# A change to a kernel

A Trainium2 kernel in Tile. Each change is traced through the code before it is run; then its result is given, and at the end why.

## The kernel

This version passes the check below. Parts that the changes do not touch are left out, as marked.

~~~python
import math
from contextlib import ExitStack
from itertools import zip_longest
import concourse.bass as bass
import concourse.tile as tile
from concourse import mybir
from concourse._compat import with_exitstack
F32 = mybir.dt.float32
BF16 = mybir.dt.bfloat16
I32 = mybir.dt.int32
AF = mybir.ActivationFunctionType
ALU = mybir.AluOpType
AX = mybir.AxisListType
PSUM = bass.MemoryType.PSUM
N, E, D, H, FE = 3125, 100000, 256, 8, 64
HD = D // H
P, T = 125, 25
ET = E // P
G = 8
# ... lines 20 to 23 left out
SKIP = 1.0e6
# ... lines 25 to 27 left out
NE, FF = 8, 1024
CAP = math.ceil(1.25 * N / NE)
DG = D + NE
KSEL = N // 2 - 1
NG, NR, KB = 40, 4, 5
GT = NR * KB
RUN = KB * P
# ... lines 35 to 44 left out
def indirect(idx):
    return bass.IndirectOffsetOnAxis(ap=idx, axis=0)
class Rows:
# ... lines 48 to 50 left out
    def __getitem__(self, at):
        p, t, d = at
        if isinstance(t, slice):
            assert t.start // 10 == (t.stop - 1) // 10
            return self.tiles[t.start // 10][p, slice(t.start % 10, t.start % 10 + t.stop - t.start), d]
# ... lines 56 to 62 left out
def kernel_body(ctx: ExitStack, tc: tile.TileContext, a, out):
# ... lines 64 to 70 left out
    moe_in = dram("moe_in", (NE * CAP, D + 2))
# ... lines 72 to 85 left out
    def evac(o, i, scale=1.0):
# ... lines 87 to 89 left out
        else:
            nc.scalar.activation(o, i, AF.Copy, scale=scale)
# ... lines 92 to 95 left out
    jp = const.tile([128, 128], I32, name="jp")
# ... lines 97 to 120 left out
    for h in range(4):
        s = slice(h * HD, (h + 1) * HD)
# ... lines 123 to 128 left out
    trip = keep.tile([1, 1], I32, name="trip")
    flag = keep.tile([1, 1], I32, name="flag")
    def move(engine, dst, src):
        for r in (slice(0, P // 16 * 16), slice(P // 16 * 16, P)):
# ... lines 133 to 221 left out
    WHOLE = [x1.tile([128, KB, 2 * D + H + 1], F32, name=f"KV{i}") for i in range(3)]
# ... lines 223 to 226 left out
    all_srcs = edges.tile([128, NG * GT], I32, name="srcs")
    nc.gpsimd.memset(all_srcs[96:], 0)
    srcs = all_srcs[:P]
    dl = edges.tile([P, NG * GT], F32, name="dl")
# ... lines 231 to 244 left out
    with tc.tile_pool(name="a1", bufs=1) as a1, tc.tile_pool(name="a2", bufs=2) as a2, \
            tc.tile_pool(name="a3", bufs=1) as a3, tc.tile_pool(name="a4", bufs=2) as a4, \
            tc.tile_pool(name="pa", bufs=1, space=PSUM) as pa:
# ... lines 248 to 261 left out
        for g in range(0, T, 5):
            xn = a2.tile([P, 5, D], F32, name="xn")
            mv, rs = layernorm(a2, xn, X[:, g:g + 5, :], "ln0")
            nc.scalar.activation(mean0[:, g:g + 5], mv[:, :, 0], AF.Copy)
            nc.vector.reciprocal(std[:, g:g + 5], rs)
            nc.scalar.activation(std[:, g:g + 5], std[:, g:g + 5], AF.Copy, bias=1.0)
            for i in range(5):
                nc.gpsimd.tensor_add(X[:, g + i, :], X[:, g + i, :], xn[:, i, :])
            transpose_tokens(pa, xT[:, :, g:g + 5, :], xn)
# ... lines 271 to 274 left out
        def tables():
            with tc.tile_pool(name="c0", bufs=1) as c0:
                RP, RA = NG * NR // 2, 2 * KB
                flat = "(p j) -> p j"
                sr = c0.tile([RP, 2 * RUN], I32, name="sr")
                nc.sync.dma_start(sr, a["src"].rearrange(flat, p=RP))
                dr = c0.tile([RP, 2 * RUN], I32, name="dr")
                nc.sync.dma_start(dr, a["dst"].rearrange(flat, p=RP))
                with tc.tile_pool(name="c1", bufs=1) as c1:
                    nxt = c1.tile([RP, 2 * RUN], I32, name="nxt")
# ... lines 285 to 312 left out
                    nc.scalar.activation(db, df.rearrange("p a e -> p (a e)"), AF.Copy)
                    yield
                    nc.scalar.dma_start(dl_tab.rearrange(flat, p=RP), db)
                    for o, i in ((srcs, sf), (dl, df.rearrange("p a (k e) -> p (a k) e", e=P))):
                        o = o.rearrange("p (q a) -> p q a", a=RA)
                        for a0 in range(0, RA, KB):
                            ps = pa.tile([128, 512], F32, name="prep", bufs=2)[:P, :KB * RP].rearrange("p (k q) -> p k q", k=KB)
                            for k in range(KB):
                                nc.tensor.transpose(ps[:, k, :], i[:, a0 + k, :], ident[:RP, :RP])
                                yield
                            nc.vector.tensor_copy(o[:, :, a0:a0 + KB], ps.rearrange("p k q -> p q k"))
# ... lines 324 to 351 left out
                    for c in range(NR):
                        s = slice(c * W, (c + 1) * W)
# ... lines 354 to 373 left out
                with tc.tile_pool(name="c2", bufs=1) as c2:
# ... lines 375 to 382 left out
                    qi = c2.tile(whole, I32, name="eqi")
# ... lines 384 to 398 left out
                    nc.scalar.activation(rec[:, :, 0], q, AF.Copy)
# ... lines 400 to 414 left out
                    nc.vector.memset(none, -SKIP)
# ... lines 416 to 425 left out
                    for k0 in range(0, NCW, 128):
# ... lines 427 to 435 left out
                        at = c2.tile([128, 1], I32, name="found_i", bufs=2)
# ... lines 437 to 439 left out
                        nc.gpsimd.indirect_dma_start(out=we[:nk].rearrange("p e c -> p (e c)"), out_offset=None, in_=flat_tab,
                                                     in_offset=indirect(at[:nk, 0:1]))
# ... lines 442 to 487 left out
        for t in range(T):
# ... lines 489 to 499 left out
            nc.scalar.activation(q, ps[:P, :D], AF.Copy, scale=1.0 / math.sqrt(HD))
            q3 = a2.tile([P, 3, D], BF16, name="q3", bufs=3)
            for i in range(3):
                nc.scalar.activation(q3[:, i, :], q, AF.Copy)
# ... lines 504 to 509 left out
        for x in (nc.gpsimd.memset(zero[:, :D + 1], 0.0), nc.gpsimd.memset(zero[:, D + 1:], SKIP)):
# ... lines 511 to 514 left out
        nc.gpsimd.dma_start(moe_in[:whole].rearrange("(p k) d -> p k d", p=128),
                            row(zero, [128, whole // 128, D + 2]))
        nc.gpsimd.dma_start(moe_in[whole:], zero[:NE * CAP - whole, :])
# ... lines 518 to 618 left out
    def onehot(pool, g):
        oh = pool.tile([P, GT, W], F32, name="oh")
        nc.vector.tensor_tensor(oh, col(dl[:, g * GT:(g + 1) * GT], [P, GT, W]), row(iota[:P, :W], [P, GT, W]),
                                ALU.is_equal)
        return oh
    def rows_at(pool, firsts, n, after):
        k = firsts.shape[1]
        at = pool.tile([1, k], I32, name=f"at{k}", bufs=4)
# ... lines 627 to 632 left out
    def to_window(pool, psum, seg, g, n, then=lambda i: i):
        u = pool.tile([128, n], F32, name="u")
        nc.scalar.activation(u, seg, AF.Copy)
# ... lines 636 to 640 left out
    with tc.tile_pool(name="l1", bufs=1) as l1, tc.tile_pool(name="l2", bufs=2) as l2, \
            tc.tile_pool(name="pl", bufs=1, space=PSUM) as pl:
# ... lines 643 to 653 left out
        WHOLE = WHOLE + [l1.tile([128, KB, 2 * D + H + 1], F32, name=f"KV{i}") for i in range(3, NKV)]
# ... lines 655 to 669 left out
        before = [None]
# ... lines 671 to 675 left out
        def load_features(g):
            for r in (slice(0, PF // 16 * 16), slice(PF // 16 * 16, PF)):
                nc.sync.dma_start(EF[g % 2][r, :FJ, :].rearrange("p j f -> p (j f)"), efv[r, g, :])
        def turn_features(g):
            efT = efTs[g] = l2.tile([128, PF, F2], F32, name="efT")
            for i0 in range(0, F2, 4):
                ni = min(4, F2 - i0)
                tps = pl.tile([128, 4, 128], F32, name="tr", bufs=2)
# ... lines 684 to 687 left out
                nc.scalar.activation(efT[:, :, i0:i0 + ni], tps[:, :ni, :PF].rearrange("f i p -> f p i"), AF.Copy)
        def hidden(g, k):
# ... lines 690 to 692 left out
            ps = pl.tile([128, 2, 512], F32, name="hidden")
            for s in range(2):
                f = slice(s * FE, (s + 1) * FE)
# ... lines 696 to 700 left out
        def score(g, b):
            i0, ni = SC[b]
            q = P // FJ
            sps = pl.tile([128, 3, P], F32, name="score")
            for c in range(2):
                for r in range(NR):
                    p0 = (r * KB + i0) * q
# ... lines 708 to 711 left out
        def turn_scores(g, b):
            i0, ni = SC[b]
            if b == 0:
                biases[g] = l2.tile([P, NR, KB, H], F32, name="bias")
            tps = pl.tile([128, 4, 128], F32, name="tr", bufs=2)
            for i in range(ni):
                pe(nc.tensor.transpose(tps[:P, i, :], scts[g, b][:, i, :], ident))
            nc.scalar.activation(biases[g][:, :, i0:i0 + ni, :].rearrange("p r i h -> p i r h"),
                                 tps[:P, :ni, :].rearrange("p i (r w) -> p i r w", w=W)[:, :, :, :H], AF.Copy)
        iotas = {}
        for part, n in (("hi", 2 * -(-HI // 2)), ("lo", LO)):
            iotas[part] = l1.tile([P, n], BF16, name="iota_" + part)
            nc.gpsimd.iota(iotas[part], pattern=[[1, n]], base=0, channel_multiplier=0, allow_small_or_imprecise_dtypes=True)
        bank = pl.tile([128, 512], F32, name="seg")
        seg, count = bank[:, :D + H + 1], bank[:HI, 384:384 + LO]
        def digits(g):
            ohs = []
            for part, op, by in (("hi", ALU.logical_shift_right, 6), ("lo", ALU.bitwise_and, LO - 1)):
                digit = l2.tile([P, GT], I32, name="digit")
                nc.vector.tensor_single_scalar(digit, srcs[:, g * GT:(g + 1) * GT], by, op=op)
                twice = l2.tile([P, GT, 2], BF16, name="twice")
                nc.vector.tensor_copy(twice, col(digit, [P, GT, 2]))
                ohs.append(l2.tile([P, GT, iotas[part].shape[1]], BF16, name="oh_" + part, bufs=1))
                one_hots(ohs[-1], iotas[part], twice)
# ... lines 736 to 738 left out
        def counts(ohs):
            for i in range(GT):
                pe(nc.tensor.matmul(count, ohs[0][:, i, :HI], ohs[1][:, i, :], start=i == 0, stop=i == GT - 1))
            nc.vector.tensor_add(deg, deg, count)
        outs = {}
        def turn_output(g):
            o = outs[g]
            tps = pl.tile([128, 2, 256], F32, name="tr", bufs=2)
# ... lines 747 to 749 left out
            nc.scalar.activation(outs[g], tps[:, :, :WG], AF.Copy)
        def project(g):
            oT = outs.pop(g)
            ps = pl.tile([128, 512], F32, name="tr", bufs=2)
# ... lines 754 to 756 left out
            nc.scalar.activation(ow[:, :DG], ps[:, :DG], AF.Copy)
            at = rows_at(l2, first[:1, g * NR:g * NR + 1], WG, ow[:1, :1])[0]
            nc.sync.dma_start(o_tab[at, :], ow[:, :D])
            nc.sync.dma_start(og_tab[at, :], ow[:, D:])
        ows = {}
        top = l1.tile([128, H], F32, name="top0")
        nc.vector.memset(top, NEG)
        last = None
        nkv = 0
        tops = []
        load_features(0)
        load_features(1)
        turn_features(0)
        for k in range(6):
            hidden(0, k)
        for b in range(2):
            score(0, b)
            turn_scores(0, b)
        turn_features(1)
        for g in range(NG):
            more = g + 1 < NG
            if g + 2 < NG:
                load_features(g + 2)
            oh = onehot(l2, g)
            dlb, q3 = DLB[g % 2], Q3[g % 2]
            at = rows_at(l2, first[:1, g * NR:(g + 1) * NR], W, tops[g - 2][:1, :1] if g > 1 else None)
            for k in range(NR):
                i, rows = k // 2, slice(k % 2 * WQ, k % 2 * WQ + W)
                nc.sync.dma_start(dlb[rows, i, :], rows_of(dl_tab[(g * NR + k) * RUN:(g * NR + k + 1) * RUN], W))
                nc.sync.dma_start(q3[rows, i].rearrange("p k d -> p (k d)"), q_tab[at[k], :])
            ohT = l2.tile([128, 2, RUN], BF16, name="ohT")
            nc.vector.tensor_scalar(ohT, dlb, nthq, None, op0=ALU.is_equal)
            ohs = digits(g)
            sc = l2.tile([P, GT, H], F32, name="sc")
            kvs = []
            for z in range(2):
                pair = []
                for r in range(2 * z, 2 * z + 2):
                    kv, whole = KV[nkv % NKV], WHOLE[nkv % NKV]
                    nkv += 1
                    pair.append(kv)
                    for i in range(KB):
                        e = g * GT + r * KB + i
                        nc.gpsimd.indirect_dma_start(out=whole[:, i, :2 * D], out_offset=None, in_=kv_tab,
                                                     in_offset=indirect(all_srcs[:, e:e + 1]))
                kvs += pair
                for u, i0 in enumerate(range(0, KB, 2)):
                    nt = min(2, KB - i0)
                    pss = [pl.tile([P, 2, D], F32, name="qe", bufs=2) for _ in pair]
                    for i in range(nt):
                        for k in range(3):
                            for r, ps in enumerate(pss):
                                w = slice(r * WQ, (r + 1) * WQ)
                                pe(nc.tensor.matmul(ps[:, i, :], ohT[w, z, (i0 + i) * P:(i0 + i + 1) * P], q3[w, z, k, :],
                                                    start=k == 0, stop=k == 2))
                    for kv, ps in zip(pair, pss):
                        nc.vector.tensor_mul(kv[:, i0:i0 + nt, :D], kv[:, i0:i0 + nt, :D], ps[:, :nt, :])
                    if more:
                        hidden(g + 1, 3 * z + u)
                if g:
                    (project if z else turn_output)(g - 1)
                if not more and z:
                    for i in range(0, T, 5):
                        move(nc.sync, X[:, i:i + 5, :], xrows[:, i:i + 5, :])
                for r, kv in enumerate(pair):
                    r0 = (2 * z + r) * KB
                    nc.vector.tensor_reduce(sc[:, r0:r0 + KB, :], kv[:, :, :D].rearrange("p g (h d) -> p g h d", d=HD),
                                            AX.X, ALU.add)
            nc.vector.tensor_add(sc, sc, biases[g].rearrange("p r i h -> p (r i) h"))
            mp = l2.tile([P, H], F32, name="mp")
            nc.vector.tensor_reduce(mp, sc.rearrange("p j h -> p h j"), AX.X, ALU.max)
            if more:
                score(g + 1, 0)
            counts(ohs)
            tps = pl.tile([128, 512], F32, name="tr", bufs=2)
            pe(nc.tensor.transpose(tps[:H, :P], mp, ident[:P, :P]))
            mh = l2.tile([H, 1], F32, name="mh")
            nc.vector.tensor_reduce(mh, tps[:H, :P], AX.X, ALU.max)
            if more:
                score(g + 1, 1)
            tps = pl.tile([128, 512], F32, name="tr", bufs=2)
            pe(nc.tensor.matmul(tps[:, :H], mh.to_broadcast([H, 128]), ident[:H, :H], start=True, stop=True))
            old, top = top, l2.tile([128, H], F32, name="top", bufs=4)
# ... lines 840 to 855 stand in the diff
                                            start=i == 0, stop=i == KB - 1))
            if g:
                cps = pl.tile([128, 512], F32, name="tr", bufs=2)
                pe(nc.tensor.matmul(cps[:1, :D + H + 1], sel[:, g - 1:g], last, start=True, stop=True))
                f = l2.tile([1, H], F32, name="f")
                nc.vector.tensor_sub(f, old[:1], top[:1])
                nc.scalar.activation(f, f, AF.Exp)
                car = l2.tile([1, D + H + 1], F32, name="car")
                nc.vector.tensor_tensor(car[:, :D].rearrange("p (h d) -> p h d", d=HD),
                                        cps[:1, :D].rearrange("p (h d) -> p h d", d=HD), col(f, [1, H, HD]), ALU.mult)
                nc.vector.tensor_mul(car[:, D:D + H], cps[:1, D:D + H], f)
                nc.vector.tensor_copy(car[:, D + H:], cps[:1, D + H:D + H + 1])
            if more:
                turn_scores(g + 1, 0)
                turn_scores(g + 1, 1)
            U = l2.tile([WG, D + H + 1], F32, name="U")
            nc.scalar.activation(U, to_window(l2, pl, seg, g, D + H + 1, pe), AF.Copy)
            if g + 2 < NG:
                turn_features(g + 2)
            if g:
                nc.vector.tensor_add(U[:1, :], U[:1, :], car)
            last = U
            den = U[:, D:D + H]
            low = l2.tile([WG, H], F32, name="low")
            nc.vector.tensor_scalar(low, den, LOWEST, U[:, D + H:], op0=ALU.is_lt, op1=ALU.mult)
            nc.vector.tensor_max(gap, gap, low)
            rd = l2.tile([WG, H], F32, name="rd")
            nc.vector.tensor_scalar_max(rd, den, TINY)
            nc.vector.reciprocal(rd, rd)
            o = outs[g] = l2.tile([WG, D], F32, name="o")
            nc.vector.tensor_tensor(o.rearrange("p (h d) -> p h d", d=HD),
                                    U[:, :D].rearrange("p (h d) -> p h d", d=HD), col(rd, [WG, H, HD]), ALU.mult)
            ows[g] = l2.tile([WG, DG + 1], F32, name="ow")
            nc.vector.tensor_scalar(ows[g][:, DG:], U[:, D + H:], 0.0, None, op0=ALU.is_gt)
        turn_output(NG - 1)
        project(NG - 1)
        nc.sync.dma_start(node_tab[2].rearrange("(p j) -> p j", j=LO), deg)
        nc.sync.dma_start(outdeg, node_tab[2, :N].rearrange("(p t) -> p t", t=T))
        many = l1.tile([HI, 1], F32, name="many")
        nc.vector.tensor_reduce(many, deg, AX.X, ALU.max)
        nc.vector.tensor_scalar(many, many, 256.0, None, op0=ALU.is_gt)
        nc.vector.tensor_max(bad[:HI], bad[:HI], many)
        wide = l1.tile([128, 1], F32, name="wide")
        nc.vector.tensor_reduce(wide, gap, AX.X, ALU.max)
        nc.vector.tensor_max(bad, bad, wide)
        tps = pl.tile([128, 512], F32, name="tr", bufs=2)
        nc.tensor.transpose(tps[:1, :128], bad, ident)
        worst = l1.tile([1, 1], F32, name="worst")
        nc.vector.tensor_reduce(worst, tps[:1, :128], AX.X, ALU.max)
        nc.vector.tensor_scalar(flag, worst, 0.0, None, op0=ALU.is_gt)
    def block_indices(pool, step):
        v = pool.tile([P, T], F32, name="v")
        nc.vector.tensor_scalar(v, nblk, step, None, op0=ALU.is_gt)
        b = pool.tile([P, T], F32, name="b")
        nc.vector.tensor_scalar(b, bstart, step, float(NBLK - 1), op0=ALU.add, op1=ALU.subtract)
        nc.vector.tensor_mul(b, b, v)
        bi = pool.tile([P, T], I32, name="bi")
        nc.vector.tensor_scalar_add(bi, b, float(NBLK - 1))
        return bi
    with tc.If(nc.values_load(flag[0:1, 0:1], min_val=0, max_val=1)):
        with tc.tile_pool(name="qp", bufs=1) as qp:
            Q = qp.tile([P, T, D], F32, name="Q")
            with tc.tile_pool(name="q3p", bufs=1) as q3p:
                qq = q3p.tile([P, T, 3, D], BF16, name="qq")
                nc.sync.dma_start(qq.rearrange("p t i d -> p t (i d)"),
                                  q_tab[:N].rearrange("(p t) c -> p t c", t=T))
                nc.vector.tensor_add(Q, qq[:, :, 0, :], qq[:, :, 1, :])
                nc.vector.tensor_add(Q, Q, qq[:, :, 2, :])
            with tc.tile_pool(name="ed", bufs=1) as ed:
                dsti = ed.tile([P, ET], I32, name="dsti")
                nc.sync.dma_start(dsti, a["dst"].rearrange("(p j) -> p j", j=ET))
                srci = ed.tile([P, ET], I32, name="srci")
                nc.sync.dma_start(srci, a["src"].rearrange("(p j) -> p j", j=ET))
                fill = ed.tile([128, 100, ROW], F32, name="fill")
                nc.gpsimd.memset(fill[:, :, :H], NEG)
                nc.gpsimd.memset(fill[:, :, H:], SKIP)
                nc.scalar.dma_start(rec_tab.rearrange("(p a r) c -> p a (r c)", p=128, r=100),
                                    fill.rearrange("p r c -> p (r c)")[:, None, :].to_broadcast([128, 10, 100 * ROW]))
                digit = ed.tile([P, ET], I32, name="digit")
                digits = {}
                for name, eids in (("d", dsti),):
                    for part, op, by in (("hi", ALU.logical_shift_right, 6), ("lo", ALU.bitwise_and, LO - 1)):
                        nc.vector.tensor_single_scalar(digit, eids, by, op=op)
                        f = ed.tile([P, ET], F32, name=name + part)
                        nc.vector.tensor_copy(f, digit)
                        digits[name + part] = f
# ... lines 942 to 954 left out
                with tc.tile_pool(name="b1", bufs=1) as b1, tc.tile_pool(name="b2", bufs=2) as b2, \
                        tc.tile_pool(name="pb", bufs=1, space=PSUM) as pb:
# ... lines 957 to 967 left out
                    nb_i = b1.tile([HI, LO], I32, name="nb_i")
# ... lines 969 to 995 left out
                    nbi2 = b1.tile([P, T], I32, name="nbi2")
# ... lines 997 to 1000 left out
                with tc.tile_pool(name="e1", bufs=1) as e1, tc.tile_pool(name="e2", bufs=2) as e2, \
                        tc.tile_pool(name="e3", bufs=3) as e3, tc.tile_pool(name="pe", bufs=1, space=PSUM) as pe:
# ... lines 1003 to 1012 left out
                    for j in range(0, ET, G):
# ... lines 1014 to 1028 left out
                        nc.scalar.activation(hiT, ops[:, :, :P], AF.Copy)
# ... lines 1030 to 1049 left out
                        place = e2.tile([P, G], I32, name="place")
# ... lines 1051 to 1056 left out
                        nc.scalar.activation(efT, tps, AF.Copy)
# ... lines 1058 to 1064 left out
                        sps = pe.tile([P, G, H], F32, name="score")
# ... lines 1066 to 1070 left out
                        for i in range(G):
                            s = nc.gpsimd.indirect_dma_start(out=rec_tab, out_offset=indirect(place[:, i:i + 1]),
                                                             in_=rec[:, i, :], in_offset=None)
                            tc.declare_no_dep(s.ins, group="places", reason="each edge has its own place")
                            tc.add_to_no_dep_group("places", s.ins)
            with tc.tile_pool(name="y1", bufs=1) as l1, tc.tile_pool(name="y2", bufs=2) as l2, \
                    tc.tile_pool(name="y3", bufs=3) as l3, tc.tile_pool(name="py", bufs=2, space=PSUM) as pl:
                acc = l1.tile([P, T, D], F32, name="acc")
                nc.gpsimd.memset(acc, 0.0)
                den = l1.tile([P, T, H], F32, name="den")
                nc.vector.memset(den, 0.0)
                mx = l1.tile([P, T, H], F32, name="mx")
                nc.vector.memset(mx, NEG)
                step = l1.tile([P, 1], F32, name="step")
                nc.vector.memset(step, 0.0)
                NB = 3
                KV = [l1.tile([P, G, 2 * D], F32, name=f"KV{i}") for i in range(NB)]
                for t in KV:
                    nc.vector.memset(t, 0.0)
                n = nc.values_load(trip, min_val=0, max_val=E)
                with tc.For_i(0, n, 1):
                    bi = block_indices(l2, step)
                    nc.vector.tensor_scalar_add(step, step, 1.0)
                    for t in range(T):
                        rec = l3.tile([P, G, ROW], F32, name="rec")
                        nc.gpsimd.indirect_dma_start(out=rec.rearrange("p g c -> p (g c)"), out_offset=None, in_=blk_tab,
                                                     in_offset=indirect(bi[:, t:t + 1]))
                        si = l3.tile([P, G], I32, name="si")
                        nc.vector.tensor_copy(si, rec[:, :, H])
                        kv = KV[t % NB]
                        for s in range(G):
                            nc.gpsimd.indirect_dma_start(out=kv[:, s, :], out_offset=None, in_=kv_tab,
                                                         in_offset=indirect(si[:, s:s + 1]), bounds_check=N - 1,
                                                         oob_is_err=False)
                        prod = l2.tile([P, G, D], F32, name="prod")
                        nc.vector.tensor_mul(prod, kv[:, :, :D], row(Q[:, t, :], [P, G, D]))
                        sc = l2.tile([P, G, H], F32, name="sc")
                        nc.vector.tensor_reduce(sc.rearrange("p g h -> p (g h)"),
                                                prod.rearrange("p g (h d) -> p (g h) d", d=HD), AX.X, ALU.add)
                        nc.vector.tensor_add(sc, sc, rec[:, :, :H])
                        m = l2.tile([P, H], F32, name="m")
                        nc.vector.tensor_reduce(m, sc.rearrange("p g h -> p h g"), AX.X, ALU.max)
                        nc.vector.tensor_max(m, m, mx[:, t, :])
                        old = l2.tile([P, H], F32, name="old")
                        nc.vector.tensor_sub(old, mx[:, t, :], m)
                        nc.scalar.activation(old, old, AF.Exp)
                        nc.vector.tensor_copy(mx[:, t, :], m)
                        nc.vector.tensor_sub(sc, sc, row(m, [P, G, H]))
                        ex = l2.tile([P, G, H], F32, name="ex")
                        nc.scalar.activation(ex, sc, AF.Exp)
                        es = l2.tile([P, H], F32, name="es")
                        nc.vector.tensor_reduce(es, ex.rearrange("p g h -> p h g"), AX.X, ALU.add)
                        nc.vector.tensor_mul(den[:, t, :], den[:, t, :], old)
                        nc.vector.tensor_add(den[:, t, :], den[:, t, :], es)
                        wv = l2.tile([P, G, D], F32, name="prod")
                        nc.vector.tensor_tensor(wv.rearrange("p g (h d) -> p g h d", d=HD),
                                                kv[:, :, D:].rearrange("p g (h d) -> p g h d", d=HD),
                                                ex[:, :, :, None].to_broadcast([P, G, H, HD]), ALU.mult)
                        ps = pl.tile([P, D], F32, name="ps")
                        mm(ps, [(ident[:P, :P], wv[:, s, :]) for s in range(G)])
                        at = acc[:, t, :].rearrange("p (h d) -> p h d", d=HD)
                        nc.vector.tensor_mul(at, at, col(old, [P, H, HD]))
                        nc.vector.tensor_add(acc[:, t, :], acc[:, t, :], ps)
                nc.vector.tensor_scalar_max(den, den, TINY)
                nc.vector.reciprocal(den, den)
                nc.vector.tensor_mul(den, den, col(hasin, [P, T, H]))
                orows, ogrows = (tab[:N].rearrange("(p t) c -> p t c", t=T) for tab in (o_tab, og_tab))
                for t in range(T):
                    o = l2.tile([P, D], F32, name="o")
                    nc.vector.tensor_tensor(o.rearrange("p (h d) -> p h d", d=HD),
                                            acc[:, t, :].rearrange("p (h d) -> p h d", d=HD),
                                            col(den[:, t, :], [P, H, HD]), ALU.mult)
                    oT = l2.tile([128, 2, P], F32, name="oT")
                    transpose_one(pl, oT, o)
                    ps = pl.tile([P, DG], F32, name="pw")
                    mm(ps, [(oT[:, k, :], wo[:, k, :]) for k in range(2)])
                    o = l2.tile([P, DG + 1], F32, name="ow")
                    nc.vector.tensor_copy(o[:, :DG], ps)
                    nc.vector.tensor_copy(o[:, DG:], hasin[:, t:t + 1])
                    nc.sync.dma_start(orows[:, t, :], o[:, :D])
# ... lines 1151 to 1157 stand in the diff
    win_rows = win_tab.rearrange("p (c j o) -> p c j o", c=2, o=2)
    values = g1.tile([128, T * CW], BF16, name="values")
    nc.gpsimd.iota(values, pattern=[[1, T * CW]], base=0, channel_multiplier=0,
                   allow_small_or_imprecise_dtypes=True)
    def build(b, adj, pool, psum, pe=lambda x: x, bufs=4):
        k0, k1 = b * CB // CW, min((b + 1) * CB // CW, NCW)
        ends_of = pool.tile([128, 2, CB // CW * CT, 2], BF16, name="ends_of")
        nc.sync.dma_start(ends_of[:, :, :(k1 - k0) * CT, :], win_rows[:, :, k0 * CT:k1 * CT, :])
        for k in range(k0, k1, 2):
            op = pool.tile([128, 2 * CT, P + 1], BF16, name="op", bufs=bufs)
            oc = pool.tile([128, 2 * CT, T * CW], BF16, name="oc", bufs=bufs)
            for c, oh in enumerate((op, oc)):
                one_hots(oh, values[:, :oh.shape[2]], ends_of[:, c, (k - k0) * CT:(k - k0 + 2) * CT, :])
            ps = psum.tile([P, 2, T * CW], F32, name="build", bufs=bufs)
            for j in range(2 * CT):
                pe(nc.tensor.matmul(ps[:, j // CT, :], op[:, j, :P], oc[:, j, :], start=j % CT == 0,
                                    stop=j % CT == CT - 1))
            at = (k * CW) % CB
            nc.scalar.activation(adj[:, :, at:at + 2 * CW].rearrange("p t (k d) -> p k t d", d=CW),
                                 ps.rearrange("p k (t d) -> p k t d", d=CW), AF.Copy)
            yield
    with_adj = ctx.enter_context(ExitStack())
    odd = with_adj.enter_context(tc.tile_pool(name="adj", bufs=1)).tile([P, T, CB], BF16, name="adj1")
    with tc.tile_pool(name="f1", bufs=1) as f1, tc.tile_pool(name="f2", bufs=2) as f2, \
            tc.tile_pool(name="pf", bufs=2, space=PSUM) as pf:
        orows, ogrows = (tab[:N].rearrange("(p t) c -> p t c", t=T) for tab in (o_tab, og_tab))
        for i, g in enumerate(range(0, T, 5)):
            move(nc.scalar if i % 2 else nc.sync, xn[:, g:g + 5, :], orows[:, g:g + 5, :])
        lgo = f1.tile([P, T, NE + 1], F32, name="lgo")
        nc.scalar.dma_start(lgo, ogrows)
        gbias = load_row(f1, a["L0_ffn_gate_b"], "gbias")
        b1 = load(f1, a["L0_ffn_b1"], [128, NE, 8], "fb1")
        b2 = f1.tile([128, NE, D], F32, name="fb2")
        nc.sync.dma_start(b2.rearrange("p e d -> p (e d)"), rows_of(a["L0_ffn_b2"], 128))
        wts = {}
        def load_expert(e):
            w1 = f2.tile([128, 2, FF], F32, name="w1")
            nc.sync.dma_start(w1, a["L0_ffn_w1"][e].rearrange("(c p) n -> p c n", p=128))
            w2 = f2.tile([128, 8, D], F32, name="w2")
            nc.sync.dma_start(w2, a["L0_ffn_w2"][e].rearrange("(c p) n -> p c n", p=128))
            wts[e] = w1, w2
        load_expert(0)
        load_expert(1)
        for g in range(0, T, 5):
            nc.vector.tensor_add(X[:, g:g + 5, :], X[:, g:g + 5, :], xn[:, g:g + 5, :])
        nc.scalar.activation(hasin, lgo[:, :, NE], AF.Copy)
        mv, rs = layernorm(f1, xn, X, "ln1", scalar=True)
        lg = f1.tile([P, T, NE], F32, name="lg")
        nc.vector.tensor_add(lgx, lgx, lgo[:, :, :NE])
        shift = f1.tile([P, T], F32, name="shift")
        nc.vector.tensor_sub(shift, mv[:, :, 0], mean0)
        nc.vector.tensor_tensor(lg, col(shift, [P, T, NE]), row(gsum, [P, T, NE]), ALU.mult)
        nc.vector.tensor_sub(lg, lgx, lg)
        nc.vector.tensor_mul(lg, lg, col(rs, [P, T, NE]))
        nc.vector.tensor_add(lg, lg, row(gbias, [P, T, NE]))
        S3 = [P, T, NE]
        r1 = f1.tile([P, T], F32, name="r1")
        nc.vector.tensor_reduce(r1, lg, AX.X, ALU.max)
        nc.vector.tensor_sub(lg, lg, col(r1, S3))
        nc.scalar.activation(lg, lg, AF.Exp)
        nc.vector.tensor_reduce(r1, lg, AX.X, ALU.add)
        nc.vector.reciprocal(r1, r1)
        nc.vector.tensor_mul(lg, lg, col(r1, S3))
        prob = f1.tile([P, T], F32, name="prob")
        nc.vector.tensor_reduce(prob, lg, AX.X, ALU.max)
        one = f1.tile(S3, F32, name="one")
        nc.vector.tensor_tensor(one, lg, col(prob, S3), ALU.is_equal)
        nc.vector.tensor_scalar(one, one, -float(NE), float(NE), op0=ALU.mult, op1=ALU.add)
        nc.vector.tensor_add(one, one, row(iota[:P, :NE], S3))
        expert = f1.tile([P, T], F32, name="expert")
        nc.vector.tensor_reduce(expert, one, AX.X, ALU.min)
        nc.vector.tensor_tensor(one, row(iota[:P, :NE], S3), col(expert, S3), ALU.is_equal)
        cum = f1.tile(S3, F32, name="cum")
        nc.vector.tensor_copy(cum[:, 0, :], one[:, 0, :])
        for t in range(1, T):
            nc.vector.tensor_add(cum[:, t, :], cum[:, t - 1, :], one[:, t, :])
        ps = pf.tile([128, 512], F32, name="mm", bufs=2)
        mm(ps[:P, :NE], [(upper[:P, :P], cum[:, T - 1, :])])
        before = f1.tile([P, NE], F32, name="before")
        nc.vector.tensor_copy(before, ps[:P, :NE])
        nc.vector.tensor_add(cum, cum, row(before, S3))
        nc.vector.tensor_mul(cum, cum, one)
        pos = f1.tile([P, T], F32, name="pos")
        nc.vector.tensor_reduce(pos, cum, AX.X, ALU.add)
        nc.vector.tensor_scalar_add(pos, pos, -1.0)
        kept = f1.tile([P, T], F32, name="kept")
        nc.vector.tensor_scalar(kept, pos, float(CAP), None, op0=ALU.is_lt)
        nc.vector.tensor_copy(xw[:, :, D], prob)
        slot = f1.tile([P, T], F32, name="slot")
# ... lines 1247 to 1256 stand in the diff
        adjs = {0: STY.bitcast(BF16)[:P, :T * CB].rearrange("p (t n) -> p t n", n=CB)}
        for _ in build(0, adjs[0], f2, pf, bufs=2):
            pass
        adjs[1] = odd
        second = build(1, odd, f2, pf, bufs=2)
        for _ in range(13):
            next(second)
        SUB = [(0, 128), (128, 128), (256, 128), (384, CAP - 384)]
        big = f1.tile([128, D], F32, name="big")
        nc.gpsimd.memset(big, 10000.0)
        nbig = f1.tile([128, D], F32, name="nbig")
        nc.gpsimd.memset(nbig, -10000.0)
        for e in range(NE):
            w1, w2 = wts.pop(e)
            bt = f2.tile([128, 2, CAP], F32, name="bt")
            pss = [pf.tile([128, 512], F32, name="tr", bufs=2) for _ in range(2)]
            xes = []
            for s0, ns in SUB:
                xe = f2.tile([128, D + 2], F32, name="xe", bufs=8)
                xes.append(xe)
                nc.sync.dma_start(xe[:ns], moe_in[e * CAP + s0:e * CAP + s0 + ns, :])
                for k in range(2):
                    nc.tensor.transpose(pss[k][:, s0:s0 + ns], xe[:ns, k * 128:(k + 1) * 128], ident[:ns, :ns])
            for k in range(2):
                evac(bt[:, k, :], pss[k][:, :CAP])
            hT = []
            for f in range(8):
                hT.append(f2.tile([128, CAP], F32, name="hT", bufs=10))
                ps = pf.tile([128, 512], F32, name="mm", bufs=2)
                mm(ps[:, :CAP], [(w1[:, k, f * 128:(f + 1) * 128], bt[:, k, :]) for k in range(2)])
                nc.scalar.activation(hT[f], ps[:, :CAP], AF.Relu, bias=b1[:, e, f:f + 1])
            for _ in range(4):
                next(second, None)
            for (s0, ns), xe in zip(SUB, xes):
                ps = pf.tile([128, 512], F32, name="mm", bufs=2)
                mm(ps[:ns, :D], [(hT[f][:, s0:s0 + ns], w2[:, f, :]) for f in range(8)])
                who = f2.tile([128, 1], I32, name="who", bufs=4)
                nc.vector.tensor_copy(who[:ns], xe[:ns, D + 1:])
                y = f2.tile([128, D], F32, name="y", bufs=3)
                nc.vector.tensor_add(y[:ns], ps[:ns, :D], b2[:ns, e, :])
                nc.vector.tensor_scalar(y[:ns], y[:ns], xe[:ns, D:D + 1], None, op0=ALU.mult)
                r = f2.tile([128, D], F32, name="yr", bufs=3)
                nc.gpsimd.memset(r[:ns], 0.0)
                ok = f2.tile([128, D], I32, name="ok")
                nc.vector.tensor_tensor(ok[:ns], y[:ns], y[:ns], ALU.is_equal)
                nc.vector.copy_predicated(r[:ns], ok[:ns], y[:ns])
                for op, bound, by in ((ALU.is_gt, FLT_MAX, big), (ALU.is_lt, -FLT_MAX, nbig)):
                    ok = f2.tile([128, D], I32, name="ok")
                    nc.vector.tensor_scalar(ok[:ns], y[:ns], bound, None, op0=op)
                    nc.vector.copy_predicated(r[:ns], ok[:ns], by[:ns])
                s = nc.gpsimd.indirect_dma_start(out=y_tab, out_offset=indirect(who[:ns, 0:1]), in_=r[:ns], in_offset=None,
                                                 bounds_check=N - 1, oob_is_err=False)
                tc.declare_no_dep(s.ins, group="results", reason="each token has one result")
                tc.add_to_no_dep_group("results", s.ins)
            if e + 2 < NE:
                load_expert(e + 2)
    ST = STY[:, :2 * T * P].rearrange("f (c t p) -> f c t p", c=2, p=P)
    rod = g1.tile([P, T], F32, name="rod")
    nc.vector.tensor_scalar_max(rod, outdeg, 1.0)
    nc.scalar.activation(rod, rod, AF.Sqrt)
    nc.vector.reciprocal(rod, rod)
    with tc.tile_pool(name="m1", bufs=1) as m1, tc.tile_pool(name="m2", bufs=2) as m2, \
            tc.tile_pool(name="pm", bufs=2, space=PSUM) as pm:
        f3 = m1.tile([P, T, 3, D], BF16, name="f3")
        yrows = y_tab.rearrange("(p t) d -> p t d", t=T)
        for g in range(0, T, 5):
            r = slice(g, g + 5)
            y = m2.tile([P, 5, D], F32, name="yg")
            move(nc.scalar if g % 2 else nc.sync, y, yrows[:, r, :])
            nc.vector.tensor_add(X[:, r, :], X[:, r, :], y)
            layernorm(m2, xn[:, r, :], X[:, r, :], "ln2", scalar=True)
            rest = [m2.tile([P, 5, D], F32, name=f"rest{i}", bufs=2 - i) for i in range(2)]
            for i in range(5):
                t = g + i
                nc.scalar.activation(f3[:, t, 0, :], xn[:, t, :], AF.Copy, scale=rod[:, t:t + 1])
                nc.vector.scalar_tensor_tensor(rest[0][:, i, :], xn[:, t, :], rod[:, t:t + 1], f3[:, t, 0, :], op0=ALU.mult,
                                               op1=ALU.subtract)
            nc.scalar.activation(f3[:, r, 1, :], rest[0], AF.Copy)
            nc.vector.tensor_sub(rest[1], rest[0], f3[:, r, 1, :])
            nc.scalar.activation(f3[:, r, 2, :], rest[1], AF.Copy)
# ... lines 1337 to 1365 left out
    with tc.If(nc.values_load(flag[0:1, 0:1], min_val=0, max_val=1)):
        with tc.tile_pool(name="sp", bufs=1) as sp, tc.tile_pool(name="z1", bufs=1) as z1, \
                tc.tile_pool(name="z2", bufs=2) as z2, tc.tile_pool(name="z3", bufs=3) as z3, \
                tc.tile_pool(name="pz", bufs=2, space=PSUM) as pz:
            S = sp.tile([P, T, D], F32, name="SA")
            feat_rows = feat_tab[:N].rearrange("(p t) d -> p t d", t=T)
            for t in range(T):
                f = z2.tile([P, D], F32, name="feat")
                nc.vector.tensor_scalar(f, xn[:, t, :], rod[:, t:t + 1], None, op0=ALU.mult)
# ... lines 1375 to 1382 left out
            with tc.For_i(0, n, 1):
                bi = block_indices(z2, step)
                nc.vector.tensor_scalar_add(step, step, 1.0)
                for t in range(T):
                    rec = z3.tile([P, G, ROW], F32, name="rec")
                    nc.gpsimd.indirect_dma_start(out=rec.rearrange("p g c -> p (g c)"), out_offset=None, in_=blk_tab,
                                                 in_offset=indirect(bi[:, t:t + 1]))
                    si = z3.tile([P, G], I32, name="si")
                    nc.vector.tensor_scalar_min(si, rec[:, :, H], float(N))
                    ft = z3.tile([P, G, D], F32, name="ft")
                    for s in range(G):
                        nc.gpsimd.indirect_dma_start(out=ft[:, s, :], out_offset=None, in_=feat_tab,
                                                     in_offset=indirect(si[:, s:s + 1]))
# ... lines 1396 to 1400 left out
    with tc.tile_pool(name="h1", bufs=1) as h1, tc.tile_pool(name="h2", bufs=2) as h2, \
            tc.tile_pool(name="ph", bufs=1, space=PSUM) as ph:
        xT = h1.tile([128, 2, T, P], F32, name="xT")
        transpose_tokens(ph, xT, xn)
# ... lines 1405 to 1416 left out
        f1 = load_w(h1, a["L1_ffn_w1"], "fw1")
# ... lines 1418 to 1421 left out
        br = load_row(g1, a["L1_ffn_br"], "br")
# ... lines 1423 to 1431 left out
        def elu1(dst, ps, pool, name, bufs=2):
            lo = pool.tile(list(dst.shape), F32, name=name, bufs=bufs)
            nc.vector.tensor_scalar_min(lo, ps, 0.0)
            nc.scalar.activation(lo, lo, AF.Exp)
# ... lines 1436 to 1440 left out
        for t in range(T):
# ... lines 1442 to 1446 left out
            nc.scalar.activation(vt[:, :, :128], ps[:P, D:].rearrange("p (c e) -> p c e", c=2), AF.Copy)
# ... lines 1448 to 1503 left out
        def mixer(t0, nt):
# ... lines 1505 to 1512 left out
            for i, t in enumerate(ts):
# ... lines 1514 to 1522 left out
                nc.vector.tensor_add(x1[:, i, :], x1[:, i, :], xn[:, t, :])
# ... lines 1524 to 1549 left out
        w = g1.tile([P, T], F32, name="w")
        Y = STY[:P].rearrange("p (t d) -> p t d", d=D)
        def ffn(t0, nt, pieces=False):
# ... lines 1553 to 1569 left out
            def first(hT, i0, n, fs):
                for f in fs:
                    ps = bank()
                    mmp(ps[:, :n * P], [(f1[:, k, f * 128:(f + 1) * 128], bt[:, k, i0 * P:(i0 + n) * P]) for k in range(2)])
# ... lines 1574 to 1600 left out
        for i, (t0, nt) in enumerate(order):
            steps = mixer(t0, nt)
            for slot in range(3):
# ... lines 1604 to 1608 left out
                if i and slot == 0:
# ... lines 1610 to 1616 left out
        part = small("part", I32)
        nc.gpsimd.iota(part, pattern=[[0, 1]], base=0, channel_multiplier=1)
        cands = small("cands", I32, (128, len(digits)))
        for i, (shift, n) in enumerate(digits):
            nc.vector.tensor_scalar(cands[:, i:i + 1], part, n - 1, shift, op0=ALU.bitwise_and,
                                    op1=ALU.logical_shift_left)
        best, thr, turn_, cand, low = (small(n, I32) for n in ("best", "thr", "turn", "cand", "low"))
# ... lines 1624 to 1679 left out
        chosen = small("chosen", I32, (P, T))
        nc.vector.tensor_copy(chosen, more)
        ov = out.rearrange("(p t) d -> p t d", t=T)
        for g in range(5):
            r = slice(5 * g, 5 * g + 5)
# ... lines 1685 to 1721 left out
~~~

## The check

Each version is built for the chip and then run in the instruction-level simulator with its race detector on. The run must end, and the outputs must be finite and agree with the reference within bounds. A version can fail by a data race, a semaphore race, a deadlock, NaN or inf, wrong values, a read of memory that it has not written, or a refusal by the build. The simulator fills memory that was never written with NaN and refuses most reads of bytes that still belong to an earlier tile. Tile gives a tile its slot at its first write; tiles of one tag take their slots in the order in which the code first writes them, while other ready work may be reordered; a deadlock over slots is found when the kernel is built. The race detector takes semaphore waits and drains, with what follows from them, as order. Queue order serves between TensorE's matmuls and transposes, except in the row-tile case below; on another engine it does not order a compute instruction's write after an earlier compute instruction's read, whatever the distance. It also counts as data races, when nothing orders them, two engines on one PSUM bank and 32-partition quadrant, reads included; two matmuls from different row tiles of one tiling mode into one bank and quadrant; and two Pool instructions in which different Q7 cores both read or both write the same 16 partitions, the cores being counted from each operand's start partition. A wait on an engine's compute instruction covers its earlier compute instructions. Most reads of SBUF or PSUM bytes last written under another tensor's name are refused, padding included.

## Change 1, to the kernel above

~~~diff
--- before.py
+++ after.py
@@ -840,16 +840,12 @@
             nc.vector.tensor_max(top, old, tps[:, :H])
             tops.append(top)
             nc.vector.tensor_sub(sc, sc, row(top[:P], [P, GT, H]))
-            exps = pl.tile([128, 3, P], F32, name="score")[:P].rearrange("p a b -> p (a b)")
-            exps = exps[:, :GT * H].rearrange("p (j h) -> p j h", h=H)
             for z in range(2):
-                part = slice(2 * z * KB, 2 * (z + 1) * KB)
-                nc.scalar.activation(exps[:, part, :], sc[:, part, :], AF.Exp)
                 for r in range(2 * z, 2 * z + 2):
-                    ex = exps[:, r * KB:(r + 1) * KB, :]
+                    ex = kvs[r][:, :, 2 * D:2 * D + H]
+                    nc.scalar.activation(ex, sc[:, r * KB:(r + 1) * KB, :], AF.Exp)
                     v = kvs[r][:, :, D:2 * D].rearrange("p g (h d) -> p g h d", d=HD)
                     nc.vector.tensor_tensor(v, v, ex[:, :, :, None].to_broadcast([P, KB, H, HD]), ALU.mult)
-                    nc.scalar.activation(kvs[r][:, :, 2 * D:2 * D + H], ex, AF.Copy)
                 for i in range(KB):
                     for r in range(2 * z, 2 * z + 2):
                         pe(nc.tensor.matmul(seg[r * W:(r + 1) * W, :], oh[:, r * KB + i, :], kvs[r][:, i, D:],
@@ -1151,7 +1147,11 @@
                     nc.sync.dma_start(ogrows[:, t, :], o[:, D:])
     with_edges.close()
     g1 = ctx.enter_context(tc.tile_pool(name="g1", bufs=1))
-    xw = g1.tile([P, T, D + 2], F32, name="xn")
+    all_xw = g1.tile([128, T, D + 2], F32, name="xn")
+    xw = all_xw[:P]
+    n = (128 - P) * T * (D + 2)
+    nc.scalar.dma_start(all_xw[P:].rearrange("p t d -> p (t d)"),
+                        a["x"].rearrange("t d -> (t d)")[:n].rearrange("(p c) -> p c", p=128 - P))
     nc.gpsimd.iota(xw[:, :, D + 1], pattern=[[1, T]], base=0, channel_multiplier=T, allow_small_or_imprecise_dtypes=True)
     xn = xw[:, :, :D]
     STY = g1.tile([128, T * D], F32, name="STY")
@@ -1247,10 +1247,11 @@
         nc.vector.tensor_scalar_mul(slot, expert, float(CAP))
         nc.vector.tensor_add(slot, slot, pos)
         nc.vector.tensor_scalar(kept, kept, -SKIP, SKIP, op0=ALU.mult, op1=ALU.add)
-        pi = f1.tile([P, T], I32, name="pi")
-        nc.vector.tensor_add(pi, slot, kept)
+        all_pi = f1.tile([128, T], I32, name="pi")
+        nc.gpsimd.memset(all_pi[96:], int(SKIP))
+        nc.vector.tensor_add(all_pi[:P], slot, kept)
         for t in range(T):
-            s = nc.gpsimd.indirect_dma_start(out=moe_in, out_offset=indirect(pi[:, t:t + 1]), in_=xw[:, t, :],
+            s = nc.gpsimd.indirect_dma_start(out=moe_in, out_offset=indirect(all_pi[:, t:t + 1]), in_=all_xw[:, t, :],
                                              in_offset=None, bounds_check=NE * CAP - 1, oob_is_err=False)
             tc.declare_no_dep(s.ins, group="slots", reason="each token has its own slot")
             tc.add_to_no_dep_group("slots", s.ins)
~~~

### Trace

1. The diff, hunk by hunk.
- Hunk 1: `exps`, a PSUM tile of tag "score", is removed. The Exp writes straight into `kvs[r][:, :, 2 * D:2 * D + H]` in SBUF, one activation per r. The VectorE multiply reads `ex` from there, and the ScalarE Copy is gone.
- Hunk 2: `xw` becomes the view `all_xw[:P]` of a [128, 25, 258] fp32 tile of tag "xn". A new `nc.scalar.dma_start` fills partitions 125 to 127 from the first n elements of `a["x"]`.
- Hunk 3: `pi` becomes `all_pi`, [128, 25] int32. A GpSimd memset writes 1000000 on partitions 96 to 127, and a VectorE add writes partitions 0 to 124. The scatter into `moe_in` uses 128 indices and 128 source rows.

2. Hunk 1, shapes. D = 256, H = 8, KB = 5. `ex` is columns 512 to 519 of `kvs[r]`. For r = 0 the input is `sc[:, 0:5, :]`, for r = 1 `sc[:, 5:10, :]`, for r = 3 `sc[:, 15:20, :]`, each [125, 5, 8]. The definition of `KV` is left out. The old Copy wrote the same slice from a [125, 5, 8] operand, so the slice has that shape. The four ranges cover GT = 20 rows, exactly the union of the old `part` slices 0:10 and 10:20.

3. Hunk 1, values and order. Earlier `ex` was exp(sc) in fp32 in PSUM and was copied to fp32 SBUF. Now the same fp32 value lands directly. Does the multiply read `ex` before it is written? The activation is issued before `tensor_tensor(v, v, ex[...])`, on the same tile, so Tile sees a read after write and places the wait. `v` is columns 256 to 511 and `ex` 512 to 519, so the broadcast input does not overlap the output. The matmul reads `kvs[r][:, i, D:]`, columns 256 to 520, after both writers. Column 520 is not touched by the change.

4. Hunk 1, legality. The multiply now has two SBUF inputs. The Trainium skill, "VectorE: DVE Perf Modes", says two SBUF inputs that start in different quadrants can hang or be refused. Both inputs are column slices of the same `kvs[r]` and start at the same partition, which closes it.

5. Hunk 1, reuse of the KV buffers. `kv = KV[nkv % NKV]` takes four buffers per group: nkv 0 to 3 at g = 0, 80 to 83 at g = 20, 156 to 159 at g = 39. Could the Exp of a later group overwrite columns 512 to 519 while an earlier matmul or multiply still reads them? These tiles are persistent, and each access is tracked on the tile. The write after the TensorE read existed with the Copy. The write after the VectorE read is new, is across engines, and is tracked the same way. The gather writes only `whole[:, i, :2 * D]`, which stops at column 511.

6. Hunk 1, waits that leave with `exps`. Tag "score" has one slot. The old order per group was score(g+1, 0), score(g+1, 1), `exps`. So `exps` waited for the release of the second `sps`, and the next group's first `sps` waited for the release of `exps`. Now each `sps` waits only for the release of the previous `sps`. The readers of `sps` are in left-out lines. The release of a tile depends on all its accessors, so the slot is still guarded. The removed accesses were ScalarE writes and ScalarE and VectorE reads of that bank, so fewer engines meet on it. One claimant fewer adds no cycle over slots.

7. Hunk 2, the new DMA. n = 3 × 25 × 258 = 19350. The source is reshaped with p = 3 to [3, 6450]. The destination `all_xw[125:]` flattened is [3, 25 × 258] = [3, 6450]. The shapes agree. The drawn inputs are not printed. With N × D = 800000 elements the slice lies inside `x`. Each row is one contiguous run of 25800 bytes, ending at the end of the tile's row. A DMA from the scalar queue cannot cast. The destination is fp32, and the dtype of `x` is not printed, so no mismatch is shown. Partition 125 as a start is reached through dim 0. `move` already issues DMAs on partitions 112 to 124, and the port map addresses single partitions.

8. Hunk 2, space and names. Bytes per partition stay 25800. A tile reserves its bytes on all 128 partitions, so nothing grows. The name `n` is rebound here. The earlier `n` from `values_load(trip)` is used inside the first If block only. The second `For_i(0, n, 1)` follows left-out lines 1375 to 1382. In the old code `n` at that point came either from those lines or from the first block. If it came from the first block, it would now be 19350. The deciding lines are left out. Even so, that loop sits under `tc.If` on `flag`, and the verdict does not rest on it.

9. Hunk 2, who writes the scatter's source. Partitions 0 to 124: columns 0 to 255 by `layernorm(f1, xn, X, "ln1")`, column 256 by `tensor_copy(xw[:, :, D], prob)`, column 257 by the iota. Partitions 125 to 127: all 258 columns by the new DMA, under the same tile name. The iota and the DMA touch disjoint partitions of one tile, so they do not conflict. No byte of `all_xw[:, t, :]` is unwritten at t = 0, 12 or 24.

10. Hunk 3, the overlap. The memset covers partitions 96 to 127, the add covers 0 to 124. They overlap on 96 to 124. The memset is written first, and Tile orders the write after write across engines, so the add wins there. Partitions 125 to 127 keep 1000000. The memset starts on a quadrant boundary and spans 32 partitions. It has a single operand, so no core count is shifted between operands.

11. Hunk 3, Pool neighbours. The check counts two Pool instructions, when nothing orders them, in which different Q7 cores, counted from each operand's start, both read or both write the same 16 partitions. Counted from 96, core 0 writes 96 to 111 and core 1 writes 112 to 127. The previous Pool compute instruction printed is the iota of `values`, [128, ...], on another tile. The next Pool instructions are the scatter DMAs, then the memsets of `big` and `nbig`, also other tiles. The Trainium skill, "GPSIMD Engine Reference", says consecutive Pool instructions are no barrier between cores, and the hazard is one core reading what another wrote. The only reader of `all_pi` is the scatter. It must wait for the VectorE add, which itself waited for the memset's completion. That chain orders the memset before the read. Whether the detector counts pairs on unrelated bytes is not settled by the printed lines. `nc.gpsimd.memset(all_srcs[96:], 0)` has the same form.

12. Hunk 3, the indices. CAP = ceil(1.25 × 3125 / 8) = ceil(488.28) = 489, so `bounds_check` = 3911. 1000000 exceeds 3911, and `oob_is_err=False` drops those three rows, the same path that dropped tokens take through `kept` = SKIP. The repeated index never reaches `moe_in`, so the no-dependency group still holds one writer per slot. The filler from `x` reaches no output.

13. Weighing. No fault follows from the printed lines. The riskiest new access is the scatter's read of partitions 125 to 127 of `all_xw` and `all_pi`. It is closed by the new `nc.scalar.dma_start`, by the memset ordered before the add, and by `bounds_check=NE * CAP - 1, oob_is_err=False`. Remaining doubts are the Pool core rule of step 11 and the rebound `n` of step 8. The forecast is a pass.

Verdict before the run: it passes the check (chance of passing: 82 in 100).

### Result

The version passed the check. It also gave the right result on a Trainium2 chip.

## Why change 1 passed

A near version read memory that it had not written, or went out of bounds:

~~~text
RuntimeError: Attempt to read data for sbuf tensor xn_34931 (id: 3207) accessed memory that's potentially conflicting with
  - srcs_104 (line 227, id: 28)
~~~

From that version to this one:

~~~diff
--- before.py
+++ after.py
@@ -1150,4 +1150,7 @@
     all_xw = g1.tile([128, T, D + 2], F32, name="xn")
     xw = all_xw[:P]
+    n = (128 - P) * T * (D + 2)
+    nc.scalar.dma_start(all_xw[P:].rearrange("p t d -> p (t d)"),
+                        a["x"].rearrange("t d -> (t d)")[:n].rearrange("(p c) -> p c", p=128 - P))
     nc.gpsimd.iota(xw[:, :, D + 1], pattern=[[1, T]], base=0, channel_multiplier=T, allow_small_or_imprecise_dtypes=True)
     xn = xw[:, :, :D]
~~~

The change widens the scatter's source from `xw[:, t, :]`, 125 partitions, to `all_xw[:, t, :]`, 128 partitions. That was the weakest place. The iota, `layernorm(f1, xn, X, "ln1", scalar=True)` and `tensor_copy(xw[:, :, D], prob)` write through `xw = all_xw[:P]`, so they stop at partition 124. The `nc.scalar.dma_start(all_xw[P:]...)` writes partitions 125 to 127, 3 × 6450 = 19350 elements, under the tile's own name, and Tile orders the scatter after it.

The rule is the check's: most reads of SBUF or PSUM bytes last written under another tensor's name are refused, padding included. The near version lacks only that DMA and `n`. Its message names `xn_34931` against `srcs_104`. `all_srcs` is a 128-partition tile named "srcs", and `nc.gpsimd.memset(all_srcs[96:], 0)` wrote its partitions 125 to 127; after `with_edges.close()` the new tile likely took those bytes. The message does not name the reading instruction; it is likely the scatter, the one printed reader of those partitions. If so, indices of 1000000 against `bounds_check` 3911 drop the write but do not spare the read in the simulator.

In the kernel before the change the scatter read `xw[:, t, :]` only, all written. The near version on a chip: not run; its three extra rows carry the skip index, so the stale bytes likely reach no output.

The trace in hindsight. The forecast was right. Step 9 decided it: it listed the writer of every partition of `all_xw`, and steps 10 and 12 closed the index side. 

The pass settles step 11's doubt for this version only: the memset of `all_pi[96:]` raised no Pool race, but whether the detector counts pairs on unrelated bytes is still not shown; that step leaned on a like line in the passing code. Step 8's rebound `n` is settled only for the tested inputs; whether the `flag` branch was taken is not shown. Steps 2, 4 and 5 rested on the left-out definition of `KV`, step 6 on the left-out readers of `sps`, step 7 on the unprinted shape and dtype of `x`.

To carry over. When an indirect scatter's source and index tiles are widened to 128 partitions, check that the added partitions of both are written under the tile's own name before the scatter; in the simulator an out-of-bounds skip index likely does not excuse an unwritten source row.
